# Start-up order of constants, output bias and first self-attention preparation in a fused decoder-layer kernel

A Trainium2 kernel in Tile, reviewed for correctness before it was run.

## The reference

~~~python
import numpy as np
import jax
import jax.numpy as jnp
def _softmax(x, axis=-1):
    return jax.nn.softmax(x, axis=axis)
def _gelu(x):
    return jax.nn.gelu(x, approximate=True)
def _silu(x):
    return jax.nn.silu(x)
def _sigmoid(x):
    return jax.nn.sigmoid(x)
def _layernorm(x, axis=-1, eps=1e-05):
    m = jnp.mean(x, axis=axis, keepdims=True)
    v = jnp.var(x, axis=axis, keepdims=True)
    return (x - m) / jnp.sqrt(v + eps)
def _scatter_add(tgt, idx, src, axis=0):
    return tgt.at[idx].add(src)
def _segment_sum(src, seg, n):
    return jax.ops.segment_sum(src, seg, n)
kernel_name = 'mk_decoder_preln_d1_seqx_r8_994773'
def setup_inputs(seed: int=0):
    np.random.seed(seed)
    _w = jnp.asarray
    def _rec_inputs():
        import jax
        import jax.numpy as jnp
        _rk = jax.random.key(seed)
        x = -0.0002928 + 1 * jax.random.normal(jax.random.fold_in(_rk, 1), (32, 128, 128), jnp.float32)
        _lenS = 128 - jax.random.randint(jax.random.fold_in(_rk, 7), (32,), 0, max(1, 128 // 4) + 1, jnp.int32)
        _lenS2 = 128 - jax.random.randint(jax.random.fold_in(_rk, 8), (32,), 0, max(1, 128 // 4) + 1, jnp.int32)
        _ctx_1024P = jax.random.normal(jax.random.fold_in(_rk, 11), (32, 16, 128), jnp.float32)
        _ctx_1024c = jax.random.dirichlet(jax.random.fold_in(_rk, 511), 0.3 * jnp.ones((16,), jnp.float32), (32, 128))
        _ctx_1024t = jnp.einsum('bsk,bkd->bsd', _ctx_1024c, _ctx_1024P)
        _ctx_1024t = _ctx_1024t * jax.lax.rsqrt(jnp.mean(jnp.square(_ctx_1024t)) + 1e-12) * 0.953939
        ctx_1024 = -1.39393e-06 + 0.999914 * (_ctx_1024t + 0.3 * jax.random.normal(jax.random.fold_in(_rk, 611), (32, 128, 128), jnp.float32))
        return (x, ctx_1024)
    x, ctx_1024 = _rec_inputs()
    def _L0_attn_setup():
        import jax, jax.numpy as jnp
        import numpy as np
        N_HEAD = 16
        WINDOW = 128
        CAUSAL = False
        def _window_attention(x, w_in, b_in, w_out, b_out):
            B, T, D = x.shape
            H = N_HEAD
            hd = D // H
            scale = 1.0 / jnp.sqrt(jnp.float32(hd))
            qkv = jnp.einsum('btd,ed->bte', x, w_in) + b_in
            q, k, v = jnp.split(qkv, 3, axis=-1)
            q = q.reshape(B, T, H, hd).transpose(0, 2, 1, 3)
            k = k.reshape(B, T, H, hd).transpose(0, 2, 1, 3)
            v = v.reshape(B, T, H, hd).transpose(0, 2, 1, 3)
            scores = jnp.einsum('bhqd,bhkd->bhqk', q, k) * scale
            idx = jnp.arange(T)
            diff = idx[:, None] - idx[None, :]
            if CAUSAL:
                allowed = (diff >= 0) & (diff <= WINDOW)
            else:
                allowed = jnp.abs(diff) <= WINDOW
            NEG = jnp.float32(-1e+30)
            scores = jnp.where(allowed[None, None, :, :], scores, NEG)
            attn = jax.nn.softmax(scores, axis=-1)
            ctx = jnp.einsum('bhqk,bhkd->bhqd', attn, v)
            ctx = ctx.transpose(0, 2, 1, 3).reshape(B, T, D)
            out = jnp.einsum('btd,ed->bte', ctx, w_out) + b_out
            return x + out
        key = jax.random.key(seed)
        ks = jax.random.split(key, 5)
        B, T, D = (1, 512, 128)
        x = jax.random.normal(ks[0], (B, T, D), dtype=jnp.float32)
        w_in = jax.random.normal(ks[1], (3 * D, D), dtype=jnp.float32) * 0.02
        b_in = jax.random.normal(ks[2], (3 * D,), dtype=jnp.float32) * 0.02
        w_out = jax.random.normal(ks[3], (D, D), dtype=jnp.float32) * 0.02
        b_out = jax.random.normal(ks[4], (D,), dtype=jnp.float32) * 0.02
        return {'x': x, 'w_in': w_in, 'b_in': b_in, 'w_out': w_out, 'b_out': b_out}
    _L0_attn_all = _L0_attn_setup()
    _L0_attn_in = {k: v for k, v in _L0_attn_all.items() if k in ('w_in', 'b_in', 'w_out', 'b_out')}
    del _L0_attn_all
    def _L0_xattn_setup():
        import jax, jax.numpy as jnp
        import numpy as np
        B, L, DIM = (2, 256, 128)
        H, DH, W = (16, 64, 32)
        ROPE_BASE = 10000.0
        def _rope(x):
            l, d = (x.shape[1], x.shape[3])
            freqs = 1.0 / ROPE_BASE ** (jnp.arange(0, d, 2, dtype=jnp.float32) / d)
            ang = jnp.arange(l, dtype=jnp.float32)[:, None] * freqs[None, :]
            cos = jnp.cos(ang)[None, :, None, :].astype(x.dtype)
            sin = jnp.sin(ang)[None, :, None, :].astype(x.dtype)
            xe, xo = (x[..., 0::2], x[..., 1::2])
            ye = xe * cos - xo * sin
            yo = xe * sin + xo * cos
            return jnp.stack([ye, yo], axis=-1).reshape(x.shape)
        key = jax.random.key(seed)
        ks = jax.random.split(key, 7)
        sh = (B, L, DIM)
        return {'q': jax.random.normal(ks[0], sh, jnp.float32), 'k': jax.random.normal(ks[1], sh, jnp.float32), 'v': jax.random.normal(ks[2], sh, jnp.float32), 'wq': jax.random.normal(ks[3], (H * DH, DIM), jnp.float32) * 0.02, 'wk': jax.random.normal(ks[4], (H * DH, DIM), jnp.float32) * 0.02, 'wv': jax.random.normal(ks[5], (H * DH, DIM), jnp.float32) * 0.02, 'wo': jax.random.normal(ks[6], (DIM, H * DH), jnp.float32) * 0.02}
    _L0_xattn_all = _L0_xattn_setup()
    _L0_xattn_in = {k: v for k, v in _L0_xattn_all.items() if k in ('wq', 'wk', 'wv', 'wo')}
    del _L0_xattn_all
    def _L0_ffn_setup():
        import jax, jax.numpy as jnp
        import numpy as np
        B, T, C, H, E = (1, 32, 128, 256, 8)
        STD = 0.02
        key = jax.random.key(seed)
        ks = jax.random.split(key, 8)
        f32 = jnp.float32
        return {'x': jax.random.normal(ks[0], (B, T, C), f32), 'up': jax.random.normal(ks[1], (E, H, C), f32) * STD, 'gate': jax.random.normal(ks[2], (E, H, C), f32) * STD, 'down': jax.random.normal(ks[3], (E, C, H), f32) * STD, 'router': jax.random.normal(ks[4], (E, C), f32) * STD, 'w_up_s': jax.random.normal(ks[5], (H, C), f32) * STD, 'w_gate_s': jax.random.normal(ks[6], (H, C), f32) * STD, 'w_down_s': jax.random.normal(ks[7], (C, H), f32) * STD}
    _L0_ffn_all = _L0_ffn_setup()
    _L0_ffn_in = {k: v for k, v in _L0_ffn_all.items() if k in ('up', 'gate', 'down', 'router', 'w_up_s', 'w_gate_s', 'w_down_s')}
    del _L0_ffn_all
    return {'x': x, 'ctx_1024': ctx_1024, 'L0_attn_w_in': _L0_attn_in['w_in'], 'L0_attn_b_in': _L0_attn_in['b_in'], 'L0_attn_w_out': _L0_attn_in['w_out'], 'L0_attn_b_out': _L0_attn_in['b_out'], 'L0_xattn_wq': _L0_xattn_in['wq'], 'L0_xattn_wk': _L0_xattn_in['wk'], 'L0_xattn_wv': _L0_xattn_in['wv'], 'L0_xattn_wo': _L0_xattn_in['wo'], 'L0_ffn_up': _L0_ffn_in['up'], 'L0_ffn_gate': _L0_ffn_in['gate'], 'L0_ffn_down': _L0_ffn_in['down'], 'L0_ffn_router': _L0_ffn_in['router'], 'L0_ffn_w_up_s': _L0_ffn_in['w_up_s'], 'L0_ffn_w_gate_s': _L0_ffn_in['w_gate_s'], 'L0_ffn_w_down_s': _L0_ffn_in['w_down_s']}
def reference(x, ctx_1024, L0_attn_w_in, L0_attn_b_in, L0_attn_w_out, L0_attn_b_out, L0_xattn_wq, L0_xattn_wk, L0_xattn_wv, L0_xattn_wo, L0_ffn_up, L0_ffn_gate, L0_ffn_down, L0_ffn_router, L0_ffn_w_up_s, L0_ffn_w_gate_s, L0_ffn_w_down_s):
    import jax
    import jax.numpy as jnp
    def _L0_attn_ref(x, w_in, b_in, w_out, b_out):
        import jax, jax.numpy as jnp
        import numpy as np
        N_HEAD = 16
        WINDOW = 128
        CAUSAL = False
        def _window_attention(x, w_in, b_in, w_out, b_out):
            B, T, D = x.shape
            H = N_HEAD
            hd = D // H
            scale = 1.0 / jnp.sqrt(jnp.float32(hd))
            qkv = jnp.einsum('btd,ed->bte', x, w_in) + b_in
            q, k, v = jnp.split(qkv, 3, axis=-1)
            q = q.reshape(B, T, H, hd).transpose(0, 2, 1, 3)
            k = k.reshape(B, T, H, hd).transpose(0, 2, 1, 3)
            v = v.reshape(B, T, H, hd).transpose(0, 2, 1, 3)
            scores = jnp.einsum('bhqd,bhkd->bhqk', q, k) * scale
            idx = jnp.arange(T)
            diff = idx[:, None] - idx[None, :]
            if CAUSAL:
                allowed = (diff >= 0) & (diff <= WINDOW)
            else:
                allowed = jnp.abs(diff) <= WINDOW
            NEG = jnp.float32(-1e+30)
            scores = jnp.where(allowed[None, None, :, :], scores, NEG)
            attn = jax.nn.softmax(scores, axis=-1)
            ctx = jnp.einsum('bhqk,bhkd->bhqd', attn, v)
            ctx = ctx.transpose(0, 2, 1, 3).reshape(B, T, D)
            out = jnp.einsum('btd,ed->bte', ctx, w_out) + b_out
            return x + out
        return _window_attention(x, w_in, b_in, w_out, b_out)
    def _L0_xattn_ref(q, k, v, wq, wk, wv, wo):
        import jax, jax.numpy as jnp
        import numpy as np
        B, L, DIM = (2, 256, 128)
        H, DH, W = (16, 64, 32)
        ROPE_BASE = 10000.0
        def _rope(x):
            l, d = (x.shape[1], x.shape[3])
            freqs = 1.0 / ROPE_BASE ** (jnp.arange(0, d, 2, dtype=jnp.float32) / d)
            ang = jnp.arange(l, dtype=jnp.float32)[:, None] * freqs[None, :]
            cos = jnp.cos(ang)[None, :, None, :].astype(x.dtype)
            sin = jnp.sin(ang)[None, :, None, :].astype(x.dtype)
            xe, xo = (x[..., 0::2], x[..., 1::2])
            ye = xe * cos - xo * sin
            yo = xe * sin + xo * cos
            return jnp.stack([ye, yo], axis=-1).reshape(x.shape)
        b, l, _ = q.shape
        qh = (q @ wq.T).reshape(b, l, H, DH)
        kh = (k @ wk.T).reshape(b, l, H, DH)
        vh = (v @ wv.T).reshape(b, l, H, DH).transpose(0, 2, 1, 3)
        qh = _rope(qh).transpose(0, 2, 1, 3)
        kh = _rope(kh).transpose(0, 2, 1, 3)
        scores = jnp.einsum('bhqd,bhkd->bhqk', qh, kh) * DH ** (-0.5)
        i = jnp.arange(l)[:, None]
        j = jnp.arange(l)[None, :]
        window_mask = (j <= i) & (j >= i - W)
        scores = jnp.where(window_mask, scores, -1e+30)
        probs = jax.nn.softmax(scores, axis=-1)
        out = jnp.einsum('bhqk,bhkd->bhqd', probs, vh)
        out = out.transpose(0, 2, 1, 3).reshape(b, l, H * DH)
        return out @ wo.T
    def _L0_ffn_ref(x, up, gate, down, router, w_up_s, w_gate_s, w_down_s):
        import jax, jax.numpy as jnp
        import numpy as np
        B, T, C, H, E = (1, 32, 128, 256, 8)
        STD = 0.02
        b, t, c = x.shape
        x_ = x.reshape(b * t, c)
        logits = x_ @ router.T
        idx = jnp.argmax(logits, axis=-1)
        onehot = jax.nn.one_hot(idx, router.shape[0], dtype=x.dtype)
        u = jnp.einsum('bc,ehc->ebh', x_, up)
        g = jnp.einsum('bc,ehc->ebh', x_, gate)
        h = jax.nn.silu(g) * u
        ye = jnp.einsum('ebh,ech->ebc', h, down)
        y = jnp.einsum('ebc,be->bc', ye, onehot)
        ys = jax.nn.silu(x_ @ w_gate_s.T) * (x_ @ w_up_s.T) @ w_down_s.T
        return (y + ys).reshape(b, t, c)
    x = x + _L0_attn_ref(_layernorm(x, axis=-1), L0_attn_w_in, L0_attn_b_in, L0_attn_w_out, L0_attn_b_out)
    x = x + _L0_xattn_ref(_layernorm(x, axis=-1), ctx_1024, ctx_1024, L0_xattn_wq, L0_xattn_wk, L0_xattn_wv, L0_xattn_wo)
    x = x + _L0_ffn_ref(_layernorm(x, axis=-1), L0_ffn_up, L0_ffn_gate, L0_ffn_down, L0_ffn_router, L0_ffn_w_up_s, L0_ffn_w_gate_s, L0_ffn_w_down_s)
    return x
_drawn_inputs = setup_inputs
def setup_inputs(seed=0):
    import zlib
    import numpy as np
    out = dict(_drawn_inputs(seed))
    spreads = {}
    factors = {'L0_attn_w_in': 8.0,
     'L0_attn_b_in': 8.0,
     'L0_attn_w_out': 8.0,
     'L0_attn_b_out': 5.525,
     'L0_xattn_wq': 8.0,
     'L0_xattn_wk': 8.0,
     'L0_ffn_up': 8.0,
     'L0_ffn_gate': 8.0,
     'L0_ffn_down': 8.0,
     'L0_ffn_router': 8.0,
     'L0_ffn_w_up_s': 8.0,
     'L0_ffn_w_gate_s': 8.0,
     'L0_ffn_w_down_s': 8.0}
    for name, (base, spread) in spreads.items():
        noise = np.random.default_rng([zlib.crc32(name.encode()), seed]).standard_normal(out[name].shape)
        drawn = base * np.exp(spread * noise) if base else spread * noise
        out[name] = jnp.asarray(drawn.astype(out[name].dtype))
    for name, factor in factors.items():
        out[name] = (out[name] * factor).astype(out[name].dtype)
    return out
~~~

## The kernel before

This version read memory that it had not written, or went out of bounds:

~~~text
RuntimeError: Attempt to read data for sbuf tensor bo_sb_144 (id: 40) accessed memory that's uninitialized
~~~

~~~python
from contextlib import ExitStack
import concourse.bass as bass
import concourse.tile as tile
from concourse import mybir
from concourse._compat import with_exitstack
from concourse.masks import make_identity
F32 = mybir.dt.float32
BF16 = mybir.dt.bfloat16
I32 = mybir.dt.int32
AF = mybir.ActivationFunctionType
ALU = mybir.AluOpType
AX = mybir.AxisListType
PSUM = bass.MemoryType.PSUM
P = 128
B = 32
T = 128
D = 128
NH = 16
NG = 4
HD1 = 8
HD2 = 64
E2 = NH * HD2
WINDOW = 32
NE = 8
FF = 256
CB = 4
NCH = B // CB
CT = CB * T
HB = 2
HT = HB * T
LEAD = 8
EPS = 1e-5
NEG = -1e30
ROW = 2 * D + 1
NBLK = B * T // P + NE - 1
ROWS = NE * B * T + (NBLK + 1) * P
@with_exitstack
def decoder_kernel(
    ctx: ExitStack,
    tc: tile.TileContext,
    x: bass.AP,
    ctxT: bass.AP,
    wq1: bass.AP,
    wk1: bass.AP,
    wv1: bass.AP,
    bqk1: bass.AP,
    bv1: bass.AP,
    wo1: bass.AP,
    bo1: bass.AP,
    wq2: bass.AP,
    wk2: bass.AP,
    wv2: bass.AP,
    wo2: bass.AP,
    rope: bass.AP,
    select: bass.AP,
    up: bass.AP,
    down: bass.AP,
    shared_e: bass.AP,
    router: bass.AP,
    out: bass.AP,
):
    nc = tc.nc
    out_rows = out.rearrange("b t d -> (b t) d")
    const = ctx.enter_context(tc.tile_pool(name="const", bufs=1))
    big = ctx.enter_context(tc.tile_pool(name="big", bufs=2))
    work = ctx.enter_context(tc.tile_pool(name="work", bufs=2))
    small = ctx.enter_context(tc.tile_pool(name="small", bufs=4))
    ps_q = ctx.enter_context(tc.tile_pool(name="ps_q", bufs=1, space=PSUM))
    ps_b = ctx.enter_context(tc.tile_pool(name="ps_b", bufs=4, space=PSUM))
    dram = ctx.enter_context(tc.tile_pool(name="dram", bufs=1, space=bass.MemoryType.DRAM))
    E = mybir.EngineType
    ctx.enter_context(tc.manual_schedule(engines={E.PE, E.DVE, E.Activation, E.SP}))
    def bank(name):
        return ps_b.tile([P, 512], F32, tag="bank", name=name)
    def quad(name):
        return ps_q.tile([P, NG, 512], F32, tag="quad", name=name)
    x_all = const.tile([P, B, D], F32, name="x_all")
    def load(src, shape, name, eng):
        t = const.tile(shape, F32, name=name)
        eng.dma_start(out=t, in_=src)
        return t
    def load_x(c):
        bs = slice(c * CB, (c + 1) * CB)
        nc.sync.dma_start(out=x_all[:, bs, :], in_=x[bs].rearrange("b t d -> t b d"))
    load_x(0)
    wq1_sb = load(wq1, [P, P], "wq1_sb", nc.scalar)
    wk1_sb = load(wk1, [P, P], "wk1_sb", nc.scalar)
    bqk1_sb = load(bqk1, [P, 2], "bqk1_sb", nc.scalar)
    sel_sb = load(select, [P, 2, NG], "sel_sb", nc.scalar)
    wv1_sb = load(wv1, [P, D], "wv1_sb", nc.scalar)
    bv1_sb = load(bv1, [P, 1], "bv1_sb", nc.scalar)
    bo1_sb = load(bo1.partition_broadcast(P), [P, D], "bo1_sb", nc.scalar)
    wo1_sb = load(wo1, [P, D], "wo1_sb", nc.scalar)
    load_x(1)
    rope_sb = load(rope, [P, 2, 3, T], "rope_sb", nc.sync)
    wk2_sb = load(wk2, [P, NG, 2, P], "wk2_sb", nc.sync)
    wq2_sb = load(wq2, [P, NG, 2, P], "wq2_sb", nc.sync)
    wv2_sb = load(wv2, [P, E2], "wv2_sb", nc.sync)
    wo2_sb = load(wo2, [P, E2 // P, D], "wo2_sb", nc.sync)
    for c in range(2, NCH):
        load_x(c)
    router_sb = load(router, [P, NE], "router_sb", nc.sync)
    s_all = load(shared_e, [P, 2 * FF + FF // P * D], "shared_sb", nc.sync)
    s_up = s_all[:, : 2 * FF].rearrange("p (w f) -> p w f", w=2)
    s_down = s_all[:, 2 * FF :].rearrange("p (f d) -> p f d", f=FF // P)
    mhalf = const.tile([P, CB], F32, name="mhalf")
    nc.gpsimd.memset(mhalf, -0.5)
    ident = const.tile([P, P], F32, name="ident")
    make_identity(nc, ident)
    ident_h = const.tile([P, P], BF16, name="ident_h")
    nc.vector.tensor_copy(ident_h, ident)
    maxima = [const.tile([P, NG, 32], BF16, name=f"max{n}") for n in range(2)]
    for t in maxima:
        nc.gpsimd.memset(t, 0.0)
    parts = const.tile([P, NG, P], BF16, name="parts")
    nc.vector.tensor_copy(parts, sel_sb[:, 1, :, None].to_broadcast([P, NG, P]))
    nc.vector.tensor_scalar(bqk1_sb[:, 0:1], bqk1_sb[:, 0:1], HD1**-0.5, None, ALU.mult)
    ones_pad = const.tile([P, NG, 32], F32, name="ones_pad")
    arena = const.tile([P, 6 * 1024], F32, name="arena")
    m1 = [
        arena[:, n * 2048 : (n + 1) * 2048].rearrange("p (w j t) -> p w j t", w=2, j=NG)
        for n in range(2)
    ]
    v1 = [
        arena[:, (4 + n) * 1024 : (5 + n) * 1024].rearrange("p (i j d) -> p i j d", i=HB, j=NG)
        for n in range(2)
    ]
    w_up = arena[:, : 4 * 1024].rearrange("p (e u f) -> p e u f", e=NE, u=2)
    w_down = arena[:, 4 * 1024 :].rearrange("p (e f d) -> p e f d", e=NE, f=FF // P)
    mask, mask_t = (const.tile([P, NG, T], BF16, name=n) for n in ("mask", "mask_t"))
    ones = const.tile([P, P], F32, name="ones")
    rank = const.tile([P, NE], F32, name="rank")
    earlier = const.tile([P, P], F32, name="earlier")
    first_row = const.tile([P, NE], F32, name="first_row")
    place = const.tile([P, B], I32, name="place")
    token = const.tile([P, B + 1], I32, name="token")
    seen = const.tile([P, NE], F32, name="seen")
    blank = work.tile([P, 4, ROW], F32, tag="row", name="blank")
    bo_sb = const.tile([P, D], F32, name="bo_sb")
    def constants_values(n):
        nc.gpsimd.memset(v1[n], 0.0)
    def constants_sums():
        nc.gpsimd.memset(ones_pad, 0.0)
        for j in range(NG):
            nc.gpsimd.memset(ones_pad[:, j, j * HD1 : (j + 1) * HD1], 1.0)
    def output_bias():
        bv_rep = const.tile([P, P], F32, name="bv_rep")
        nc.vector.tensor_copy(bv_rep, bv1_sb.to_broadcast([P, P]))
        pb = bank("pb")
        nc.tensor.matmul(pb[:, :D], bv_rep, wo1_sb, start=True, stop=True)
        nc.vector.tensor_tensor(bo_sb, pb[:, :D], bo1_sb, ALU.add)
    def constants_cross():
        nc.gpsimd.memset(ones, 1.0)
        for m, sign in ((mask, 1), (mask_t, -1)):
            nc.gpsimd.memset(m, 0.0)
            for r in range(NG):
                part = m[32 * r : 32 * r + 32]
                for base, s in ((0, sign), (WINDOW, -sign)):
                    nc.gpsimd.affine_select(
                        out=part, in_=part, compare_op=ALU.is_ge, fill=NEG,
                        base=base, pattern=[[32 * s, NG], [-s, T]], channel_multiplier=s,
                    )
    def constants_experts():
        for e in range(NE):
            nc.gpsimd.memset(rank[:, e : e + 1], float(NE - e))
            nc.gpsimd.memset(first_row[:, e : e + 1], float(e * B * T))
        nc.gpsimd.memset(seen, 0.0)
        nc.gpsimd.memset(earlier, 1.0)
        nc.gpsimd.affine_select(
            out=earlier, in_=earlier, compare_op=ALU.is_gt, fill=0.0,
            base=0, pattern=[[1, P]], channel_multiplier=-1,
        )
        nc.gpsimd.iota(token, pattern=[[T, B + 1]], base=0, channel_multiplier=1)
        nc.gpsimd.memset(blank, 0.0)
        nc.vector.tensor_copy(
            blank[:, :, 2 * D :].bitcast(I32).rearrange("p r o -> p (r o)"),
            token[:, B :].to_broadcast([P, 4]),
        )
    rows_in = dram.tile([ROWS, ROW], F32, name="rows_in")
    blanks = list(range(0, ROWS, 4 * P))
    def fill_rows():
        r0 = blanks.pop(0)
        nc.sync.dma_start(
            out=rows_in[r0 : r0 + 4 * P].rearrange("(p r) d -> p r d", p=P), in_=blank
        )
    mvs = {}
    def stats(kind, b):
        st = small.tile([P, 6], F32, tag="stats", name=f"stats_{kind}{b}")
        nc.vector.bn_stats(out=st, in_=x_all[:, b, :])
        if (kind, b // 2) not in mvs:
            mvs[kind, b // 2] = small.tile(
                [P, 2, 2], F32, tag=f"mv_{kind}", name=f"mv_{kind}{b // 2}", bufs=8
            )
        nc.vector.bn_aggr(out=mvs[kind, b // 2][:, b % 2, :], in_=st)
    def normed(kind, bs, xn):
        for n in range(0, len(bs), 2):
            name = f"{kind}{bs[n]}"
            mv = mvs[kind, bs[n] // 2]
            rstd = small.tile([P, 2], F32, tag="rstd", name=f"rstd_{name}")
            nc.gpsimd.tensor_scalar(
                rstd, mv[:, :, 1:2].rearrange("p b o -> p (b o)"), EPS, None, ALU.add
            )
            nc.gpsimd.tensor_tensor(rstd, rstd, mhalf[:, :2], ALU.pow)
            for i in range(2):
                nc.gpsimd.tensor_scalar(
                    xn[:, n + i, :], x_all[:, bs[n + i], :], mv[:, i, 0:1], rstd[:, i : i + 1],
                    ALU.subtract, ALU.mult,
                )
    def turned(kind, bs, xn):
        name = f"{kind}{bs[0]}"
        pt = bank(f"pxn_{name}")
        for i in range(len(bs)):
            nc.tensor.transpose(pt[:, i * T : (i + 1) * T], xn[:, i, :], ident)
        xnT = work.tile([P, len(bs) * T], F32, tag=f"xnT_{kind}", name=f"xnT_{name}")
        nc.scalar.copy(xnT, pt[:, : len(bs) * T])
        return xnT
    def prep_self(h):
        name = f"s{h}"
        st = {"v": v1[h % 2], "bs": [h * HB + i for i in range(HB)]}
        bs = st["bs"]
        def norm():
            st["xn"] = work.tile([P, HB, D], F32, tag="xn", name=f"xn_{name}")
            for b in bs:
                stats("s", b)
            normed("s", bs, st["xn"])
        def turn():
            st["xnT"] = turned("s", bs, st["xn"])
            xs = x_all[:, bs[0] : bs[0] + HB, :]
            nc.gpsimd.tensor_tensor(xs, xs, st["xn"], ALU.add)
            nc.gpsimd.tensor_tensor(
                xs, xs, bo_sb[:, None, :].to_broadcast([P, HB, D]), ALU.add
            )
        def project():
            pp = bank(f"pqk_{name}")
            for which, w, scale in ((1, wk1_sb, 1.0), (0, wq1_sb, HD1**-0.5)):
                key = "qk"[which]
                to = pp[:, which * HT : (which + 1) * HT]
                nc.tensor.matmul(to, w, st["xnT"], start=True, stop=True)
                t = big.tile([P, HT], F32, tag=f"{key}1", name=f"{key}1_{name}")
                nc.scalar.activation(
                    t, to, AF.Identity, bias=bqk1_sb[:, which : which + 1], scale=scale
                )
                st[key], st[f"{key}m"] = t, m1[h % 2][:, which]
                for j in range(NG):
                    to, one = st[f"{key}m"][:, j, :], sel_sb[:, 0, j : j + 1]
                    if h >= LEAD // HB or j == 0:
                        nc.gpsimd.tensor_scalar(to, t, one, None, ALU.mult)
                    elif j == 2:
                        nc.scalar.activation(to, t, AF.Copy, scale=one)
                    else:
                        nc.vector.tensor_scalar(to, t, one, None, ALU.mult)
        def values():
            pp = bank(f"pv_{name}")
            for i in range(HB):
                nc.tensor.matmul(
                    pp[:, i * D : (i + 1) * D], st["xnT"][:, i * T : (i + 1) * T], wv1_sb,
                    start=True, stop=True,
                )
            pv = pp[:, : HB * D].rearrange("p (i r j d) -> p i r j d", i=HB, r=NG, j=NG)
            for j in range(NG):
                to = st["v"][:, :, j, :].rearrange("p i (r c) -> p i r c", r=NG)
                nc.scalar.copy(to[:, :, :, j * HD1 : (j + 1) * HD1], pv[:, :, :, j, :])
        return st, [norm, turn, project, values]
    def prep_cross(h):
        name = f"c{h}"
        st = {"bs": [h * HB + i for i in range(HB)]}
        bs = st["bs"]
        def norm():
            st["mem"] = work.tile([P, HT], F32, tag="mem", name=f"mem_{name}")
            nc.sync.dma_start(out=st["mem"], in_=ctxT[:, h * HT : (h + 1) * HT])
            st["xn"] = work.tile([P, HB, D], F32, tag="xn_c", name=f"xn_{name}")
            normed("c", bs, st["xn"])
        def tiles():
            st["q"] = big.tile([P, NG, 2, HT], F32, tag="q", name=f"q2_{name}", bufs=3)
            st["k"] = big.tile([P, NG, 2, HT], F32, tag="k", name=f"k2_{name}", bufs=3)
        def turn():
            st["xnT"] = turned("c", bs, st["xn"])
        def rotate(which, g):
            if "q" not in st:
                tiles()
            w, src = ((wq2_sb, st.get("xnT")), (wk2_sb, st["mem"]))[which]
            tag = f"{name}_{which}_{g}"
            ps = bank(f"pr_{tag}")
            for m in range(2):
                nc.tensor.matmul(
                    ps[:, m * HT : (m + 1) * HT], w[:, g, m, :], src, start=True, stop=True
                )
            ps = ps.rearrange("p (m b t) -> p m b t", m=2, b=HB)
            cs, sc = (
                rope_sb[:, which, m : m + 2, None, :].to_broadcast([P, 2, HB, T])
                for m in range(2)
            )
            t = st["qk"[which]][:, g].rearrange("p m (b t) -> p m b t", b=HB)
            u = work.tile([P, 2, HB, T], F32, tag="rope", name=f"rope_{tag}")
            nc.vector.tensor_tensor(t, ps, cs, ALU.mult)
            nc.vector.tensor_tensor(u, ps, sc, ALU.mult)
            nc.gpsimd.tensor_tensor(t[:, 0], t[:, 0], t[:, 1], ALU.subtract)
            nc.gpsimd.tensor_tensor(t[:, 1], u[:, 0], u[:, 1], ALU.add)
        def values(i, half):
            if "v" not in st:
                st["v"] = big.tile([P, HB, E2], F32, tag="v", name=f"v2_{name}")
            hs = slice(half * 512, (half + 1) * 512)
            pp = bank(f"pv_{name}_{i}_{half}")
            nc.tensor.matmul(
                pp, st["mem"][:, i * T : (i + 1) * T], wv2_sb[:, hs], start=True, stop=True
            )
            nc.scalar.copy(st["v"][:, i, hs], pp)
        k, q = ([lambda which=which, g=g: rotate(which, g) for g in range(NG)] for which in (1, 0))
        v = [lambda i=i, half=half: values(i, half) for i in range(HB) for half in range(2)]
        return st, [norm, k[0], k[1], turn, k[2], q[0], k[3], q[1], q[2], q[3]], v
    GROUPS = [slice(32 * r, 32 * r + 32) for r in range(NG)]
    class Sequence:
        def __init__(self, kind, b, i, st):
            self.kind, self.b, self.i, self.st = kind, b, i, st
            self.name = f"{kind}{b}"
            self.cols = slice(i * T, (i + 1) * T)
        def products(self, ps, a, b):
            st, cols = self.st, self.cols
            if self.kind == "self":
                for r, rows in enumerate(GROUPS):
                    nc.tensor.matmul(
                        ps[:, r, :].rearrange("p (j t) -> p j t", j=NG),
                        st[a][rows, cols], st[f"{b}m"][rows, :, cols],
                        start=True, stop=(a == "q"),
                    )
                return
            m = mask if a == "q" else mask_t
            for n, to in enumerate(GROUPS):
                for r, rows in enumerate(GROUPS):
                    nc.tensor.matmul(
                        ps[to, r, :].rearrange("p (j t) -> p j t", j=NG),
                        ident_h[rows, rows], m[rows, n, None, :].to_broadcast([32, NG, T]),
                        start=True, stop=False,
                    )
            for g in range(NG):
                for par in range(2):
                    for r, rows in enumerate(GROUPS):
                        nc.tensor.matmul(
                            ps[:, r, g * T : (g + 1) * T],
                            st[a][rows, g, par, cols], st[b][rows, g, par, cols],
                            start=False, stop=(a == "q" and g == NG - 1 and par == 1),
                        )
        def maxima(self):
            ps = quad(f"s_{self.name}")
            self.products(ps, "q", "k")
            nm = small.tile([P, NG, NG], F32, tag="nm", name=f"nm_{self.name}")
            nc.vector.tensor_reduce(
                nm, ps.rearrange("p r (j t) -> p r j t", j=NG), AX.X, ALU.max, negate=True
            )
            self.nm = maxima[self.b % 2]
            hi, mid, lo = (self.nm[:, :, m * NG : (m + 1) * NG] for m in range(3))
            rest = small.tile([P, NG, NG], F32, tag="nm1", name=f"nm1_{self.name}")
            nc.vector.tensor_copy(hi, nm)
            nc.vector.tensor_tensor(rest, nm, hi, ALU.subtract)
            nc.vector.tensor_copy(mid, rest)
            nc.vector.tensor_tensor(lo, rest, mid, ALU.subtract)
        def turn_maxima(self):
            pt = bank(f"nmT_{self.name}")[:, : T // 2].bitcast(BF16)
            nc.tensor.transpose(pt, self.nm.rearrange("p r c -> p (r c)"), ident_h)
            self.nmT = work.tile([P, T], BF16, tag="nmT", name=f"nmT_{self.name}")
            nc.scalar.copy(self.nmT, pt)
        def weights(self):
            ps = quad(f"t_{self.name}")
            self.products(ps, "k", "q")
            for j in range(NG):
                for r, rows in enumerate(GROUPS):
                    nc.tensor.matmul(
                        ps[:, r, j * T : (j + 1) * T], parts[rows, j, :], self.nmT[rows],
                        start=False, stop=(j == NG - 1),
                    )
            self.p = work.tile([P, NG, NG, T], F32, tag="p", name=f"p_{self.name}")
            nc.scalar.activation(
                self.p.rearrange("p r j t -> p (r j t)"), ps.rearrange("p r c -> p (r c)"), AF.Exp
            )
        def mix(self):
            v, p = self.st["v"], self.p
            if self.kind == "self":
                po = bank(f"o_{self.name}")
                for at, w in ((T, ones_pad), (0, None)):
                    for j in range(NG):
                        for r, rows in enumerate(GROUPS):
                            nc.tensor.matmul(
                                po[rows, at : at + T],
                                v[:, self.i, j, rows] if w is None else w[:, j, :],
                                p[:, r, j, :], start=(j == 0), stop=(j == NG - 1),
                            )
                rs = work.tile([P, NG * T], F32, tag="rs", name=f"rs_{self.name}")
                nc.vector.reciprocal(rs[:, :T], po[:, T : 2 * T])
                self.ctx = work.tile([P, 2 * NG, T], F32, tag="ctx", name=f"ctx_{self.name}")
                nc.vector.tensor_tensor(self.ctx[:, 0, :], po[:, :T], rs[:, :T], ALU.mult)
                return
            pd = bank(f"d_{self.name}")
            for r, rows in enumerate(GROUPS):
                nc.tensor.matmul(
                    pd[rows, :], ones[:, :32], p[:, r].rearrange("p g t -> p (g t)"),
                    start=True, stop=True,
                )
            rs = work.tile([P, NG * T], F32, tag="rs", name=f"rs_{self.name}")
            nc.vector.reciprocal(rs, pd)
            self.ctx = work.tile([P, 2 * NG, T], F32, tag="ctx", name=f"ctx_{self.name}")
            for half in range(2):
                po = bank(f"o_{self.name}_{half}")
                for g in range(NG):
                    for r, rows in enumerate(GROUPS):
                        at = (NG * g + r) * HD2 + 32 * half
                        nc.tensor.matmul(
                            po[rows, g * T : (g + 1) * T], v[:, self.i, at : at + 32],
                            p[:, r, g, :], start=True, stop=True,
                        )
                nc.vector.tensor_tensor(
                    self.ctx[:, half * NG : (half + 1) * NG, :].rearrange("p g t -> p (g t)"),
                    po, rs, ALU.mult,
                )
        def project(self):
            po = bank(f"y_{self.name}")
            n, w = (1, wo1_sb[:, None, :]) if self.kind == "self" else (2 * NG, wo2_sb)
            for j in range(n):
                nc.tensor.matmul(
                    po[:, :D], self.ctx[:, j, :], w[:, j, :], start=(j == 0), stop=(j == n - 1)
                )
            xs = x_all[:, self.b, :]
            nc.vector.tensor_tensor(xs, po[:, :D], xs, ALU.add)
            stats("c" if self.kind == "self" else "f", self.b)
    sent = []
    def apart(write, group, before):
        tc.declare_no_dep(write.ins, group=group, reason="no row is written twice")
        tc.add_to_no_dep_group(group, write.ins)
        before.append(write.ins.name)
    def prep_experts(c):
        name = f"f{c}"
        st = {}
        bs = [c * CB + i for i in range(CB)]
        def norm():
            st["row"] = work.tile([P, CB, ROW], F32, tag="row", name=f"row_{name}")
            normed("f", bs, st["row"][:, :, :D])
            nc.gpsimd.tensor_copy(
                st["row"][:, :, 2 * D :].bitcast(I32).rearrange("p b o -> p (b o)"),
                token[:, c * CB : (c + 1) * CB],
            )
        def turn():
            st["xnT"] = turned("f", bs, st["row"][:, :, :D])
        def choose():
            pl = bank(f"pl_{name}")
            for i in range(CB):
                nc.tensor.matmul(
                    pl[:, i * NE : (i + 1) * NE], st["xnT"][:, i * T : (i + 1) * T], router_sb,
                    start=True, stop=True,
                )
            lg = pl[:, : CB * NE].rearrange("p (b e) -> p b e", b=CB)
            top = small.tile([P, CB], F32, tag="top", name=f"top_{name}")
            nc.vector.tensor_reduce(top, lg, AX.X, ALU.max)
            eq = small.tile([P, CB, NE], F32, tag="eq", name=f"eq_{name}")
            nc.vector.tensor_tensor(
                eq, lg, top[:, :, None].to_broadcast([P, CB, NE]), ALU.is_equal
            )
            nc.vector.tensor_tensor(
                eq, eq, rank[:, None, :].to_broadcast([P, CB, NE]), ALU.mult
            )
            first = small.tile([P, CB], F32, tag="first", name=f"first_{name}")
            nc.vector.tensor_reduce(first, eq, AX.X, ALU.max)
            oh = small.tile([P, CB, NE], F32, tag="oh", name=f"oh_{name}")
            nc.vector.tensor_tensor(
                oh, eq, first[:, :, None].to_broadcast([P, CB, NE]), ALU.is_equal
            )
            before = small.tile([P, CB, NE], F32, tag="before", name=f"before_{name}")
            nc.gpsimd.tensor_copy(before[:, 0, :], seen)
            for i in range(1, CB):
                nc.gpsimd.tensor_tensor(
                    before[:, i, :], before[:, i - 1, :], oh[:, i - 1, :], ALU.add
                )
            nc.gpsimd.tensor_tensor(seen, before[:, CB - 1, :], oh[:, CB - 1, :], ALU.add)
            st["oh"], st["before"] = oh, before
        def rank_rows():
            oh, before = st["oh"], st["before"]
            pr = bank(f"pr_{name}")
            nc.tensor.matmul(
                pr[:, : CB * NE], earlier, oh.rearrange("p b e -> p (b e)"), start=True, stop=False
            )
            nc.tensor.matmul(
                pr[:, : CB * NE], ones, before.rearrange("p b e -> p (b e)"), start=False, stop=True
            )
            row = small.tile([P, CB, NE], F32, tag="where", name=f"where_{name}")
            nc.vector.tensor_tensor(
                row, pr[:, : CB * NE].rearrange("p (b e) -> p b e", b=CB),
                first_row[:, None, :].to_broadcast([P, CB, NE]), ALU.add,
            )
            nc.vector.tensor_tensor(row, row, oh, ALU.mult)
            at = small.tile([P, CB], F32, tag="at", name=f"at_{name}")
            nc.vector.tensor_reduce(at, row, AX.X, ALU.add)
            nc.vector.tensor_copy(place[:, c * CB : (c + 1) * CB], at)
        def hidden(f):
            if f == 0:
                st["h"] = work.tile([P, FF // P, CT], F32, tag="ctx", name=f"h_{name}")
            fs = slice(f * P, (f + 1) * P)
            pg = bank(f"pg_{name}_{f}")
            nc.tensor.matmul(pg, s_up[:, 0, fs], st["xnT"], start=True, stop=True)
            pu = bank(f"pu_{name}_{f}")
            nc.tensor.matmul(pu, s_up[:, 1, fs], st["xnT"], start=True, stop=True)
            sg = work.tile([P, CT], F32, tag="rs", name=f"sg_{name}_{f}")
            nc.scalar.activation(sg, pg, AF.Silu)
            nc.vector.tensor_tensor(st["h"][:, f, :], pu, sg, ALU.mult)
        def shared():
            py = bank(f"py_{name}")
            for i in range(CB):
                for f in range(FF // P):
                    nc.tensor.matmul(
                        py[:, i * D : (i + 1) * D], st["h"][:, f, i * T : (i + 1) * T],
                        s_down[:, f, :], start=(f == 0), stop=(f == FF // P - 1),
                    )
            nc.vector.tensor_tensor(
                st["row"][:, :, D : 2 * D], py.rearrange("p (b d) -> p b d", b=CB),
                x_all[:, c * CB : (c + 1) * CB, :], ALU.add,
            )
        def send():
            for i, b in enumerate(bs):
                apart(
                    nc.gpsimd.indirect_dma_start(
                        out=rows_in, out_offset=bass.IndirectOffsetOnAxis(place[:, b : b + 1], 0),
                        in_=st["row"][:, i, :], in_offset=None,
                    ),
                    "sent", sent,
                )
        return [norm, turn, choose, lambda: hidden(0), rank_rows, lambda: hidden(1), shared, send]
    order = [("self", b) for b in range(LEAD)]
    for b in range(B):
        order.append(("cross", b))
        if b + LEAD < B:
            order.append(("self", b + LEAD))
    number = {s: n for n, s in enumerate(order)}
    plan = {}
    def spread(pieces, first, end):
        for i, piece in enumerate(pieces):
            plan.setdefault(first + i * (end - first) // len(pieces), []).append(piece)
    state = {}
    for h in range(B // HB):
        state["self", h], pieces = prep_self(h)
        if h == 0:
            now = pieces
        else:
            end = number["self", h * HB]
            first = number["self", (h - 2) * HB + 1] + 2 if h > 1 else 0
            if first < end - 1:
                spread(pieces, first, end)
            else:
                spread(pieces[:2], end - 3, end - 1)
                spread(pieces[2:], first, end)
    for h in range(B // HB):
        state["cross", h], pieces, values = prep_cross(h)
        end = number["cross", h * HB]
        first = number["cross", (h - 3) * HB + 1] + 3 if h > 2 else end - 4
        spread(pieces, max(first, number["self", h * HB + 1] + 4), end)
        spread(values, max(0, number["cross", (h - 2) * HB + 1] + 3 if h > 1 else end - 1), end + 2)
    for c in range(NCH - 1):
        first = number["cross", c * CB + CB - 1] + 4
        spread(prep_experts(c), first, min(first + 8, len(order) + 3))
    last = prep_experts(NCH - 1)
    make_late = [lambda: constants_values(1), constants_cross, constants_experts]
    now[0]()
    constants_sums()
    now[1]()
    output_bias()
    now[2]()
    constants_values(0)
    now[3]()
    seqs = []
    for n in range(len(order) + 3):
        if n < len(order):
            kind, b = order[n]
            seqs.append(Sequence(kind, b, b % HB, state[kind, b // HB]))
        def at(m):
            return seqs[m] if 0 <= m < len(seqs) else None
        pieces = plan.pop(n, [])
        cut = [len(pieces) * k // 3 for k in range(4)]
        def fill(k):
            for piece in pieces[cut[k] : cut[k + 1]]:
                piece()
        if n < len(order):
            at(n).maxima()
        if s := at(n - 2):
            s.mix()
        fill(0)
        if n <= len(order) and (s := at(n - 1)):
            s.weights()
        if s := at(n - 3):
            s.project()
        fill(1)
        if n < len(order):
            at(n).turn_maxima()
        fill(2)
        if make_late:
            make_late.pop(0)()
        elif n > 5:
            for _ in range(2):
                if blanks:
                    fill_rows()
        if n == number["self", B - 1] + 4:
            nc.sync.dma_start(out=w_up, in_=up)
            nc.sync.dma_start(out=w_down, in_=down)
    assert not plan and not blanks
    for piece in last:
        piece()
    blocks = const.tile([1, 2, NBLK], I32, name="blocks")
    pc = bank("pc")
    nc.tensor.matmul(pc[:, :NE], ones, seen, start=True, stop=True)
    step = small.tile([1, B], F32, name="step", bufs=1)
    nc.gpsimd.iota(step, pattern=[[P, B]], base=0, channel_multiplier=0,
                   allow_small_or_imprecise_dtypes=True)
    count = small.tile([1, NBLK], F32, name="count", bufs=1)
    nc.gpsimd.iota(count, pattern=[[1, NBLK]], base=0, channel_multiplier=0,
                   allow_small_or_imprecise_dtypes=True)
    over = work.tile([1, NE, B], F32, tag="rs", name="over")
    nc.vector.tensor_tensor(
        over, pc[:1, :NE, None].to_broadcast([1, NE, B]),
        step[:, None, :].to_broadcast([1, NE, B]), ALU.is_gt,
    )
    need = small.tile([1, NE], F32, name="need", bufs=1)
    nc.vector.tensor_reduce(need, over, AX.X, ALU.add)
    ends = small.tile([1, NE], F32, name="ends", bufs=1)
    nc.vector.tensor_copy(ends, need)
    for e in range(1, NE):
        nc.vector.tensor_tensor(
            ends[:, e : e + 1], ends[:, e - 1 : e], need[:, e : e + 1], ALU.add
        )
    past = work.tile([1, NBLK, NE], F32, tag="rs", name="past")
    nc.vector.tensor_tensor(
        past, count[:, :, None].to_broadcast([1, NBLK, NE]),
        ends[:, None, :].to_broadcast([1, NBLK, NE]), ALU.is_ge,
    )
    expert = small.tile([1, NBLK], F32, name="expert", bufs=1)
    nc.vector.tensor_reduce(expert, past, AX.X, ALU.add)
    nc.vector.tensor_tensor(past, past, need[:, None, :].to_broadcast([1, NBLK, NE]), ALU.mult)
    start = small.tile([1, NBLK], F32, name="start", bufs=1)
    nc.vector.tensor_reduce(start, past, AX.X, ALU.add)
    nc.vector.tensor_tensor(start, count, start, ALU.subtract)
    nc.vector.tensor_scalar(start, start, float(P), None, ALU.mult)
    used = small.tile([1, NBLK], F32, name="used", bufs=1)
    nc.vector.tensor_scalar(used, expert, float(NE - 1), None, ALU.min)
    nc.vector.tensor_copy(blocks[:, 0, :], used)
    nc.vector.tensor_scalar(expert, expert, float(B * T), None, ALU.mult)
    nc.vector.tensor_tensor(start, start, expert, ALU.add)
    nc.vector.tensor_copy(blocks[:, 1, :], start)
    done = []
    class Block:
        def __init__(self, n):
            self.n = n
        def load(self):
            n = self.n
            row = nc.sync.value_load(blocks[:, 1, n : n + 1], min_val=0, max_val=ROWS - P)
            self.xb = work.tile([P, ROW], F32, tag="xb", name=f"xb_{n}", bufs=5)
            read = nc.sync.dma_start(out=self.xb, in_=rows_in[bass.ds(row, P), :])
            for name in sent:
                tc.add_manual_dep(
                    read.ins, name,
                    mybir.DependencyInfo(mybir.DependencyClass.Sync, mybir.DependencyReason.DATA),
                    reason="any row may be the write's",
                )
        def turn(self):
            n = self.n
            self.e = nc.tensor.value_load(blocks[:, 0, n : n + 1], min_val=0, max_val=NE - 1)
            pt = bank(f"xbt_{n}")
            nc.tensor.transpose(pt[:, :P], self.xb[:, :D], ident)
            self.xbT = work.tile([P, P], F32, tag="nmT", name=f"xbT_{n}")
            nc.vector.tensor_copy(self.xbT, pt[:, :P])
        def hidden(self):
            n = self.n
            pu = bank(f"pu_{n}")
            nc.tensor.matmul(
                pu, self.xbT, w_up[:, bass.ds(self.e, 1)].rearrange("p o u f -> p (o u f)"),
                start=True, stop=True,
            )
            sg = work.tile([P, FF], F32, tag="xn", name=f"sg_{n}")
            nc.scalar.activation(sg, pu[:, :FF], AF.Silu)
            self.h = work.tile([P, FF], F32, tag="xn_c", name=f"hb_{n}")
            nc.vector.tensor_tensor(self.h, pu[:, FF:], sg, ALU.mult)
        def turn_hidden(self):
            n = self.n
            ph = bank(f"ph_{n}")
            for f in range(FF // P):
                nc.tensor.transpose(
                    ph[:, f * P : (f + 1) * P], self.h[:, f * P : (f + 1) * P], ident
                )
            self.hT = work.tile([P, FF // P, P], F32, tag="xnT_s", name=f"hT_{n}")
            nc.scalar.copy(self.hT.rearrange("p f t -> p (f t)"), ph[:, :FF])
        def result(self):
            n = self.n
            py = bank(f"pyb_{n}")
            for f in range(FF // P):
                nc.tensor.matmul(
                    py[:, :D], self.hT[:, f, :],
                    w_down[:, bass.ds(self.e, 1), f, :].rearrange("p o d -> p (o d)"),
                    start=(f == 0), stop=(f == FF // P - 1),
                )
            y = work.tile([P, D], F32, tag="yb", name=f"y_{n}", bufs=4)
            nc.vector.tensor_tensor(y, py[:, :D], self.xb[:, D : 2 * D], ALU.add)
            apart(
                nc.gpsimd.indirect_dma_start(
                    out=out_rows,
                    out_offset=bass.IndirectOffsetOnAxis(self.xb[:, 2 * D :].bitcast(I32), 0),
                    in_=y, in_offset=None, bounds_check=B * T - 1, oob_is_err=False,
                ),
                "done", done,
            )
    work_list = [Block(n) for n in range(NBLK)]
    ahead = 4
    for n in range(min(ahead, NBLK)):
        work_list[n].load()
    for n in range(NBLK + 3):
        if n < NBLK:
            work_list[n].turn()
        if 0 <= n - 2 < NBLK:
            work_list[n - 2].turn_hidden()
        if 0 <= n - 1 < NBLK:
            work_list[n - 1].hidden()
        if 0 <= n - 3 < NBLK:
            work_list[n - 3].result()
        if n + ahead < NBLK:
            work_list[n + ahead].load()
def _arranged(v):
    import numpy as np
    v = {k: np.asarray(a) for k, a in v.items()}
    f = np.float32
    def pairs(w):
        return w.reshape(NG, NG, HD2 // 2, 2, D).transpose(4, 0, 3, 1, 2).reshape(D, NG, 2, P)
    w_in, b_in = v["L0_attn_w_in"], v["L0_attn_b_in"]
    rows = np.arange(P)[:, None] % 32
    select = np.stack(
        [rows // HD1 == np.arange(NG), (rows < 3 * NG) & (rows % NG == np.arange(NG))], axis=1
    ).astype(f)
    freqs = (1.0 / f(10000.0) ** (np.arange(0, HD2, 2, dtype=f) / f(HD2))).astype(f)
    ang = (np.arange(T, dtype=f)[:, None] * freqs[None, :]).astype(f)
    cos, sin = (np.tile(t(ang).astype(f).T, (NG, 1)) for t in (np.cos, np.sin))
    scale = f(HD2**-0.5)
    arrays = {
        "x": v["x"],
        "ctxT": v["ctx_1024"].reshape(B * T, D).T,
        "wq1": w_in[:D].T,
        "wk1": w_in[D : 2 * D].T,
        "wv1": w_in[2 * D :].T,
        "bqk1": b_in[: 2 * D].reshape(2, D).T,
        "bv1": b_in[2 * D :, None],
        "wo1": v["L0_attn_w_out"].T,
        "bo1": v["L0_attn_b_out"],
        "wq2": pairs(v["L0_xattn_wq"]),
        "wk2": pairs(v["L0_xattn_wk"]),
        "wv2": v["L0_xattn_wv"].T,
        "wo2": v["L0_xattn_wo"].T.reshape(NG, NG, 2, 32, D).transpose(1, 3, 2, 0, 4)
        .reshape(P, E2 // P, D),
        "rope": np.stack(
            [np.stack([c, s, c], axis=1) for c, s in ((cos * scale, sin * scale), (cos, sin))],
            axis=1,
        ),
        "select": select,
        "up": np.stack([v["L0_ffn_gate"], v["L0_ffn_up"]], axis=1).transpose(3, 0, 1, 2),
        "down": v["L0_ffn_down"].reshape(NE, D, FF // P, P).transpose(3, 0, 2, 1),
        "shared": np.concatenate(
            [
                v["L0_ffn_w_gate_s"].T,
                v["L0_ffn_w_up_s"].T,
                v["L0_ffn_w_down_s"].reshape(D, FF // P, P).transpose(2, 1, 0).reshape(P, -1),
            ],
            axis=1,
        ),
        "router": v["L0_ffn_router"].T,
    }
    return {k: np.ascontiguousarray(a) for k, a in arrays.items()}
def kernel(**inputs):
    import concourse.bacc as bacc
    from concourse.bass_utils import run_bass_kernel_spmd
    nc = bacc.Bacc("TRN2", target_bir_lowering=False, num_devices=1)
    arrays, args = {}, []
    for name, a in _arranged(inputs).items():
        arrays[f"in_{name}_dram"] = a
        args.append(
            nc.dram_tensor(
                f"in_{name}_dram", a.shape, mybir.dt.from_np(a.dtype), kind="ExternalInput"
            ).ap()
        )
    args.append(nc.dram_tensor("out_0_dram", (B, T, D), F32, kind="ExternalOutput").ap())
    with tile.TileContext(nc) as tc:
        decoder_kernel(tc, *args)
    r = run_bass_kernel_spmd(nc, [arrays], core_ids=[0])
    return r.results[0]["out_0_dram"]
~~~

## The change

The kernel runs a whole pre-norm decoder layer: 16-head self-attention, windowed cross-attention with rotary embedding, and a shared plus top-1 expert FFN. Tokens are scattered into per-expert DRAM rows, and the expert blocks gather them and scatter results to the output. The folded output bias `bo_sb` is now computed directly after the first norm, before the first `turn` adds it to the residual. The padding ones for the self-attention sums are set later, since they are first needed in the first `mix`.

~~~diff
--- before.py
+++ after.py
@@ -555,12 +555,12 @@
         spread(prep_experts(c), first, min(first + 8, len(order) + 3))
     last = prep_experts(NCH - 1)
     make_late = [lambda: constants_values(1), constants_cross, constants_experts]
     now[0]()
+    output_bias()
+    now[1]()
+    now[2]()
     constants_sums()
-    now[1]()
-    output_bias()
-    now[2]()
     constants_values(0)
     now[3]()
     seqs = []
     for n in range(len(order) + 3):
~~~

## The check

The check is the build for the chip, then a run in the instruction-level simulator with its race detector on. The run must end, and the outputs must be finite and agree with the reference within bounds. The ways it can end:

A. it passes
B. a data race: two accesses to the same memory (SBUF, PSUM or DRAM) that nothing orders, a PSUM bank conflict among them
C. a semaphore race: a wait that different increments can meet, or an increment or clear that is not ordered with a wait and can change what the wait sees
D. deadlock or hang: instructions wait on each other for ever, whether the build finds the cycle, the simulator stops, or the run times out
E. NaN or inf turns up in an output or on the way
F. wrong values: finite, but they differ from the reference by more than the check allows
G. a read of memory that was never written or still holds another tile's data, or an access out of bounds
H. the build refuses the kernel: no space, an operand or instruction that the hardware rules do not allow, or a check of the builder such as low-precision accumulation
I. the chip stops the program with an error

## The review, before the run

**The reordered start.** `bo_sb` is written by DVE in `output_bias()` and first read by Pool in `turn` (`bo_sb[:, None, :].to_broadcast`). The write is now traced first, so Tile records the read-after-write. The engine orders contain no cycle: DVE does the stats, then `bv_rep`; PE does the `pb` matmul; DVE does the add. `pb` takes one of four banks and is released by that add. The bias value is right: `bv_rep` as lhsT gives bv·wo in every partition, plus `bo1`.

**Later constants.**
- `ones_pad` is set after `project` and first read in `mix` at n=2. Safe.
- `v1[0]` is zeroed before `now[3]`. `v1[1]` is zeroed at the end of n=0, and its first copies come at n=1. Safe.
- `mask`, `mask_t` and `ones` are set at n=1 and first needed at n=8. Safe.
- `rank`, `first_row`, `seen`, `token` and `blank` are set at n=2, before n=6. Safe.

**Shared buffers.**
- Both `m1` and `v1` alternate by `h % 2`. For h=2, `project` and `values` run at n=3, after the mix of sequence 1. Safe.
- `maxima[b % 2]` serves cross 0 (n=8) and self 8 (n=9). Its transpose is traced at n=8, before the overwrite. Safe.
- Expert weights enter `arena` at `number["self", B - 1] + 4`, after the last self project. Safe.
- In PSUM, `start=True` clears a bank × quadrant's bits, not its data, as the Trainium skill's "PSUM — Partial Sum Buffer" says. The self mix finishes its sums before it starts the second group. Safe.

**`rows_in`: blank fills against token sends.** This place deserves the least trust.
- ROWS = 8·4096 + 40·128 = 37888, so `blanks` holds 74 blocks of 512 rows.
- `elif n > 5: for _ in range(2)` fills block k at n = 6 + k//2. The last block is filled at n=42.
- Cross 3 is number 14, so `prep_experts(0)` spreads its eight pieces over n=18..25, and `send` runs at n=25.
- By then 38 blocks (rows below 19456) are blank. Expert 5 starts at row 20480 (block 40, n=26), expert 6 at block 48 (n=30), expert 7 at block 56 (n=34).
- Chunk 1 sends at n=33, still before expert 7's first block.

A token of chunk 0 routed to expert 5, 6 or 7 is therefore written at n=25. A later `fill_rows` in program order then writes `blank` over it.

The no-dependency group in `apart` covers only the sends. Tile should keep write-after-write order between a send and a later fill, so the blank wins deterministically. If that edge were incomplete, the two DMAs would race instead.

With roughly even routing, about 64 tokens per expert per chunk are at stake, so roughly 256 of 4096 tokens are lost. `assert not plan and not blanks` checks only that the fills finish by the end.

A blanked row carries index `token[:, B:]` = 4096 + p. The final scatter drops it through `bounds_check=B * T - 1, oob_is_err=False`. No other instruction writes those tokens' rows of `out`, so they stay unwritten. The simulator fills unwritten memory with NaN, so the output should not be finite. If the runner zeroes outputs first, the same loss appears as finite wrong values.

The earlier failure stopped the run at the first `turn`, long before any send, so it says nothing about this part.

**Remaining items.**
- The block loads have manual Sync edges to every name in `sent`.
- Unused blocks point at rows from 32768 on, which hold only blanks.
- Slots and operand rules are unchanged from a version that built and began simulating.

A 8%, B 14%, C 1%, D 3%, E 42%, F 26%, G 4%, H 1%, I 1%

Forecast: E.

## The result

The version produced NaN or inf.

~~~text
output 0 (32, 128, 128): relative error nan (under 2e-2 is asked for); farthest at (0, 2, 0): nan for 20.633575439453125; 27392 of 524288 elements are not finite
~~~

## The repair

A later version passed the same check. Against the failing version:

~~~diff
--- before.py
+++ after.py
@@ -512,6 +512,7 @@
                 x_all[:, c * CB : (c + 1) * CB, :], ALU.add,
             )
         def send():
+            assert not blanks
             for i, b in enumerate(bs):
                 apart(
                     nc.gpsimd.indirect_dma_start(
@@ -589,8 +590,8 @@
         fill(2)
         if make_late:
             make_late.pop(0)()
-        elif n > 5:
-            for _ in range(2):
+        else:
+            for _ in range(4):
                 if blanks:
                     fill_rows()
         if n == number["self", B - 1] + 4:
~~~

## Which parts matter

Each of these was run through the same check:

- only the part of the repair at lines 515 to 515 (from `for i, b in enumerate(bs):`) of the failing version: was refused by the build ("AssertionError:  /   line 781, in kernel: decoder_kernel(tc, *args) /   line 590, in decoder_kernel: fill(2)")
- only the part of the repair at lines 592 to 593 (from `elif n > 5:`) of the failing version: passed the check

## Why

**The fault.** The rows of `rows_in` are blanked too slowly, so some blanks land on rows that already hold tokens. The lines are `elif n > 5:` and `for _ in range(2):` around `fill_rows()`, set against the trip at which `send` runs.

**When the fills run.** `ROWS` is 8·4096 + 40·128 = 37888, so `blanks` has 74 blocks of 512 rows. Block k is filled at trip n = 6 + k//2, and the last at n = 42.

**When the sends run.**
- Cross sequence 3 is entry 14 of `order`, so the eight pieces of `prep_experts(0)` fall on n = 18 to 25, with `send` at n = 25. It runs before that trip's own fills, when 38 blocks (rows below 19456) are blank.
- Cross sequence 7 is entry 22, so chunk 1 sends at n = 33.

**What is overwritten.** Each expert's region starts at `e * B * T`.
- Expert 5 starts at row 20480, block 40, filled at n = 26.
- Expert 6 starts at row 24576, block 48, filled at n = 30.
- Expert 7 starts at row 28672, block 56, filled at n = 34.

Chunk 0 loses its tokens for experts 5, 6 and 7, and chunk 1 loses those for expert 7. Chunk 2 sends at n = 41, after these blocks are filled.

**How it becomes NaN.** A blanked row carries the index 4096 + p, taken from `token[:, B :]`. The last scatter drops it through `bounds_check=B * T - 1, oob_is_err=False`. Nothing else writes that token's row of `out`, and the simulator fills unwritten memory with NaN. The message counts 27392 elements, which is exactly 214 rows of 128. Even routing would lose about 4·64 = 256.

**The repair.** `else:` with `range(4)` starts at n = 3 and fills 74 blocks in 19 trips, ending at n = 21. That is before the first send, so it cures the fault, and alone it passed the check. By count, four per trip from n = 6 would end at n = 24 and also suffice (not run). Two per trip from n = 3 would end at n = 39 and would not (not run).

`assert not blanks` cures nothing. Alone it made the build stop at `fill(2)`, which shows that the build reached a send while blocks were still to be filled. It stays as a guard.

**Unrelated.** Moving `output_bias()` ahead of `now[1]()` removed the earlier uninitialised read and let the run reach this older fault. The fill loop is the same in both versions.

**Not settled.** The routing counts per expert are not printed, nor whether the lost elements are whole rows. The race detector reported nothing, which fits a fill ordered after the send, but the edge itself is not shown.

## On a chip

Yes, provided that Tile orders each later fill after the send, as its tracking of writes should: on a chip the same tokens would then be blanked and dropped. Their rows of `out` would keep whatever the buffer held before, which need not be NaN. This rests on the code, and no chip run is shown.

## The review in hindsight

The review named the fault and chose the right letter. The step that decided it was setting two schedules side by side: "block k at n = 6 + k//2" against "`send` runs at n=25". It then turned expert starts into block numbers and found experts 5 to 7 still to be blanked, and expert 7 for chunk 1.

It followed the blank's index through the bounds check to an unwritten row of `out`, which separated NaN from merely wrong values. Its estimate of 256 lost tokens rested on even routing; the run lost the equivalent of 214. It also declined to count the earlier failure as evidence for this part, since that run stopped before any send. The assertion-only run later confirmed the overlap of fills and sends. No real flaw shows.

## What to carry to other kernels

When a buffer is initialised in slices spread over loop trips, work out the trip of the last slice and the trip of the first real write, and check each region between them. An assertion that the slices are finished at the end of the loop does not show that they precede the data; put it at the first write, as `assert not blanks` in `send` does. Ordered writes can still be in the wrong order, and a race detector need not object. When a repair lets a run get further, code past the old stopping point has not yet been tested.
